# A change to a kernel

A Trainium2 kernel in Tile for eight cores. Each change is traced through the code before it is run; then its result is given, and at the end why.

## The inputs

From the reference program:

~~~python
kernel_name = 'mk_vit_tower_d1_tok_img768_r4_f9647e'
_drawn_inputs = setup_float32
~~~

## The kernel

This version passes the check below.

~~~python
import numpy as np
import concourse.bass as bass
from concourse import mybir
BF = mybir.dt.bfloat16
F32 = mybir.dt.float32
AF = mybir.ActivationFunctionType
OP = mybir.AluOpType
ET = mybir.EngineType
U = 76
G1 = 40
EPS = 1e-5
def input_shard_spec():
    return {"x": (("core_a", "core_b", "hbm"), None, None, None)}
def _consts():
    repa = np.zeros((128, U), np.float32)
    repb = np.zeros((128, U), np.float32)
    eq = np.zeros((128, U), np.float32)
    for im in range(2):
        o = im * G1
        for a in range(36):
            ph, pw = a // 6, a % 6
            (repb if pw >= 3 else repa)[(36 if ph >= 3 else 0) + a, o + a] = 1.0
            repa[72, o + a] = 1.0
            eq[o + a, o + a] = 1.0
    return np.concatenate([repa, repb, eq], axis=1)
def kernel(tc, ins, outs):
    nc = tc.nc
    V, S, P, PE, Y = nc.vector, nc.scalar, nc.gpsimd, nc.tensor, nc.sync
    import ml_dtypes
    cst_d = nc.inline_tensor(_consts().astype(ml_dtypes.bfloat16), name="cst_tab")
    NC = 3 * U
    with tc.sbuf_pool(name="sb", bufs=1) as sb, tc.psum_pool(name="ps", bufs=1) as ps, \
            tc.manual_schedule(engines={ET.PE, ET.Activation, ET.SP, ET.DVE, ET.Pool}):
        def st(shape, dt=BF, name=None):
            return sb.tile(shape, dt, name=name)
        def pt(shape, tag, dt=F32):
            return ps.tile(shape, dt, name=tag, tag=tag)
        def im2(ap):
            return ap.rearrange("p ... (b l) -> p ... b l", b=2)
        S.preload_act_table_set("natural_log_exp_and_others")
        cst = st([128, NC], name="cst")
        xs = st([112, 16 * U], name="xs")
        cw = st([96, 2, 768], name="cw")
        posb = st([73, 384], name="posb")
        wi = st([96, 2, 1025], name="wi")
        wd = st([96, 2], name="wd")
        cwk = st([128, 5, 4], name="cwk")
        cb = st([1, 640], name="cb")
        sc = st([U, 3], name="sc")
        n1 = st([96, 2], name="n1")
        n2 = st([96, 2], name="n2")
        nw = st([128, 3], name="nw")
        wo = st([128, 3, 192], name="wo")
        w1 = st([96, 2, 768], name="w1")
        w2 = st([128, 6, 192], name="w2")
        wg = st([96, 2, 8], name="wg")
        ew1 = st([97, 8, 2, 384], name="ew1")
        ew2 = st([128, 8, 3, 192], name="ew2")
        eb2 = st([8, 192], name="eb2")
        z0 = st([128, 512], name="z0")
        ones = st([128, 128], name="ones")
        V.memset(z0[:], 0.0)
        V.memset(ones[:], 1.0)
        V.memset(xs[0:32, 576:16 * G1], 0.0)
        V.memset(xs[32:64, :], 0.0)
        x = ins["x"]
        cwd = ins["L0_tok_conv_w"][:, :, :, :].rearrange("(a p) c i j -> p a (c i j)", p=96)
        pos = ins["L0_tok_pos_table"][:, :]
        def loadx(q, c, b):
            q.dma_start(out=xs[c * 16:(c + 1) * 16, b * 16 * G1:b * 16 * G1 + 576].rearrange("p (h w) -> p h w", h=6),
                        in_=x[b, c, :, :].rearrange("(ph i) w -> i ph w", i=16))
        Y.dma_start(out=cw[:, 0, :], in_=cwd[:, 0, :])
        Y.dma_start(out=cw[:, 1, :], in_=cwd[:, 1, :])
        for c in (1, 2):
            for b in range(2):
                loadx(Y, c, b)
        Y.dma_start(out=wd[:], in_=ins["L0_attn_in_proj_W"][:, 1024:1025].rearrange("(p c) n -> p (c n)", c=2))
        Y.dma_start(out=n1[:], in_=ins["L0_attn_norm1_w"][:].rearrange("(p c) -> p c", c=2))
        Y.dma_start(out=posb[72:73, 0:192], in_=ins["L0_tok_conv_b"][:].unsqueeze(0))
        Y.dma_start(out=cst[:], in_=cst_d[:, :])
        Y.dma_start(out=sc[:, 0:1], in_=ins["L0_attn_A_log"][:].unsqueeze(0).to_broadcast([U, 1]))
        Y.dma_start(out=sc[:, 2:3], in_=ins["L0_attn_dt_bias"][:].unsqueeze(0).to_broadcast([U, 1]))
        Y.dma_start(out=wi[:], in_=ins["L0_attn_in_proj_W"][:, :].rearrange("(p c) n -> p c n", c=2))
        Y.dma_start(out=cb[:], in_=ins["L0_attn_conv_b"][:].unsqueeze(0))
        Y.dma_start(out=sc[:, 1:2], in_=ins["L0_attn_D"][:].unsqueeze(0).to_broadcast([U, 1]))
        Y.dma_start(out=wo[:], in_=ins["L0_attn_out_proj_W"][:, :].rearrange("(c p) n -> p c n", c=3))
        Y.dma_start(out=nw[:], in_=ins["L0_attn_ssm_norm_w"][:].rearrange("(c p) -> p c", c=3))
        Y.dma_start(out=n2[:], in_=ins["L0_attn_norm2_w"][:].rearrange("(p c) -> p c", c=2))
        Y.dma_start(out=w1[:], in_=ins["L0_attn_mlp_W1"][:, :].rearrange("(p c) n -> p c n", c=2))
        Y.dma_start(out=w2[:], in_=ins["L0_attn_mlp_W2"][:, :].rearrange("(p c) n -> p c n", c=6))
        Y.dma_start(out=wg[:], in_=ins["L0_ffn_Wg"][:, :].rearrange("(p c) n -> p c n", c=2))
        Y.dma_start(out=eb2[:], in_=ins["L0_ffn_b2"][:, :])
        Y.dma_start(out=ew1[96:97, :, 0, :], in_=ins["L0_ffn_b1"][:, :].unsqueeze(0))
        for h in range(2):
            es = slice(4 * h, 4 * h + 4)
            Y.dma_start(out=ew1[0:96, es, :, :], in_=ins["L0_ffn_W1"][es, :, :].rearrange("e (p c) n -> p e c n", c=2))
        for h in range(2):
            es = slice(4 * h, 4 * h + 4)
            Y.dma_start(out=ew2[:, es, :, :], in_=ins["L0_ffn_W2"][es, :, :].rearrange("e (p c) n -> p e c n", c=3))
        loadx(P, 0, 0)
        loadx(P, 0, 1)
        ident = st([128, 128], name="ident")
        P.affine_select(ident[:], ones[:], [[-1, 128]], OP.is_equal, 0.0, base=0, channel_multiplier=1)
        idU = ident[0:U, 0:U]
        P.dma_start(out=cwk[:], in_=ins["L0_attn_conv_w"][:, :].rearrange("(q p) k -> p q k", p=128))
        for o in range(2):
            P.dma_start(out=posb[36 * o:36 * o + 36, :],
                        in_=bass.AP(pos.tensor, o * 32 * 192, [[160 * 192, 6], [5 * 192, 6], [1, 384]]))
        repA = cst[0:73, 0:U]
        repB = cst[0:72, U:2 * U]
        eq = cst[0:U, 2 * U:3 * U]
        bW = pt([128, 512], "bW")
        def warm(n, cols=128):
            for _ in range(n):
                PE.matmul(bW[:, 0:cols], z0[:, 0:128], z0[:, 0:cols], start=True, stop=True, skip_group_check=True)
        mh = st([U, 1], F32, name="mh")
        V.memset(mh[:], -0.5)
        ee = st([U, 1], F32, name="ee")
        V.memset(ee[:], float(np.e))
        epc = st([U, 1], F32, name="epc")
        V.memset(epc[:], EPS)
        ep2 = st([U, 1], F32, name="ep2")
        V.memset(ep2[:], EPS * EPS)
        onf = st([U, 96], F32, name="onf")
        V.memset(onf[:], 1.0)
        xr = st([128, 5, U + 3], name="xr")
        V.memset(xr[:, :, 0:3], 0.0)
        hg = st([128, 8, 3, U], name="hg")
        V.memset(hg[:, :, :, 36:G1], 0.0)
        xF = st([97, 2, U], name="xF")
        V.memset(xF[96:97, :, :], 1.0)
        def pow_rs(a, name):
            r = st([U, 1], F32, name=name)
            P.tensor_tensor(r[:], a, mh[:], OP.pow)
            return r
        def rstd(v, name, scale=1.0, eps=None):
            lv = st([U, 1], F32, name=name + "l")
            S.activation(lv[:], v, AF.Ln, scale=scale, bias=(epc if eps is None else eps)[:, 0:1])
            r = st([U, 1], F32, name=name)
            S.activation(r[:], lv[:], AF.Exp, scale=-0.5)
            return r
        dg = st([128, 5, 4, 128], name="dg")
        cwf = st([128, 5, 4], F32, name="cwf")
        def mkdg(eng, q, ks=range(4)):
            for k in ks:
                if eng is S:
                    S.activation(dg[:, q, k, :], ident[:], AF.Copy, scale=cwf[:, q, k:k + 1])
                else:
                    V.tensor_scalar(dg[:, q, k, :], ident[:], cwk[:, q, k:k + 1], None, OP.mult)
        pws = [pt([128, 8, 96], f"b{h}", BF) for h in range(3)]
        for h in range(3):
            PE.matmul(pws[h][:].rearrange("p j o -> p (j o)").bitcast(F32), z0[:, 0:128], z0[:, 0:384], start=True, stop=True)
        warm(2, 512)
        warm(1)
        wT = st([112, 8, 192], name="wT")
        for a in range(2):
            for j in range(8):
                for u in range(2):
                    bank = pws[0] if a == 0 else pws[1 + j // 4]
                    PE.transpose(bank[u * 64:u * 64 + 48, j, :], cw[:, a, u * 8 + j:768:16], ident[0:96, 0:96])
        warm(5)
        V.tensor_copy(wT[:, :, 0:96], pws[0][0:112, :, :])
        V.tensor_copy(xs[64:112, 0:16 * U - 8], xs[0:48, 8:16 * U])
        V.tensor_copy(cwf[:], cwk[:])
        mkdg(V, 3)
        mkdg(V, 4)
        mkdg(V, 1, range(2))
        S.copy(wT[:, 0:4, 96:192], pws[1][0:112, 0:4, :])
        S.copy(wT[:, 4:8, 96:192], pws[2][0:112, 4:8, :])
        def pdg(q, k):
            P.tensor_scalar(dg[:, q, k, :], ident[:], cwf[:, q, k:k + 1], 1.0, OP.mult, OP.mult)
        scf = st([U, 3], F32, name="scf")
        wdn = st([96, 2], F32, name="wdn")
        P.tensor_tensor(wdn[:], wd[:], n1[:], OP.mult)
        P.tensor_copy(scf[:, 0:1], sc[:, 0:1])
        aexp = st([U, 1], F32, name="aexp")
        P.tensor_tensor(aexp[:], ee[:], scf[:, 0:1], OP.pow)
        nae = st([U, 1], F32, name="nae")
        P.tensor_scalar(nae[:], aexp[:], -1.0, 0.0, OP.mult, OP.add)
        idf = st([U, U], F32, name="idf")
        P.tensor_copy(idf[:], idU)
        P.tensor_copy(scf[:, 2:3], sc[:, 2:3])
        for q_, k_ in ((1, 2), (1, 3), (2, 0)):
            pdg(q_, k_)
        dwd = st([96, 2, 96], name="dwd")
        pwB = pt([U, 2, 96], "b3")
        wB = st([U, 192], name="wB")
        H = pt([U, 192], "bH")
        for i, j in enumerate((0, 1, 2, 3, 4, 5, 6, 7)):
            PE.matmul(H[:], xs[:, j:16 * U:16], wT[:, j, :], start=(i == 0), stop=False)
        PE.matmul(H[:], repB, posb[0:72, 192:384], start=False, stop=False)
        PE.matmul(H[:], repA, posb[0:73, 0:192], start=False, stop=True)
        for c in range(2):
            S.activation(dwd[:, c, :], ident[0:96, 0:96], AF.Copy, scale=wdn[:, c:c + 1])
        mkdg(S, 0, range(0, 3))
        for c in range(2):
            PE.matmul(pwB[:, c, :], ones[0:96, 0:U], dwd[:, c, :], start=True, stop=True)
        S.copy(wB[:].rearrange("t (p c) -> t c p", c=2), pwB[:])
        mkdg(S, 0, range(3, 4))
        warm(8)
        st1 = st([U, 6], F32, name="st1")
        mv1 = st([U, 2], F32, name="mv1")
        V.bn_stats(st1[:], H[:])
        V.bn_aggr(mv1[:], st1[:])
        Hc = st([U, 192], F32, name="Hc")
        S.copy(Hc[:], H[:])
        r2 = rstd(mv1[:, 1:2], "r2", 1.0 + EPS, ep2)
        dm1 = st([U, U], F32, name="dm1")
        P.tensor_scalar(dm1[:], idU, mv1[:, 0:1], -1.0, OP.mult, OP.mult)
        junk0 = st([U, 192], name="junk0")
        sdt = st([U, 1], F32, name="sdt")
        V.scalar_tensor_tensor(junk0[:], Hc[:], mv1[:, 0:1], wB[:], OP.subtract, OP.mult, accum_out=sdt[:])
        d2 = st([U, U], name="d2")
        V.tensor_scalar(d2[:], idU, r2[:, 0:1], None, OP.mult)
        pT = pt([96, 2, U], "b0")
        Hcv = Hc[:].rearrange("t (p c) -> t c p", c=2)
        for c in range(2):
            PE.matmul(pT[:, c, :], Hcv[:, c, :], idf[:], start=(c == 0), stop=False, skip_group_check=True)
        warm(3)
        for c in range(2):
            PE.matmul(pT[:, c, :], onf[:, 0:96], dm1[:], start=False, stop=(c == 1), skip_group_check=True)
        hF = st([96, 2, U], name="hF")
        V.tensor_tensor(hF[:], pT[:], n1[:].unsqueeze(2).to_broadcast([96, 2, U]), OP.mult)
        xep = st([U, 1], F32, name="xep")
        S.activation(xep[:], sdt[:], AF.Exp, scale=r2[:, 0:1], bias=scf[:, 2:3])
        p1 = st([U, 1], F32, name="p1")
        V.tensor_scalar(p1[:], xep[:], 1e38, 1.0, OP.min, OP.add)
        xln = st([U, 1], F32, name="xln")
        S.activation(xln[:], p1[:], AF.Ln)
        xdt = st([U, 1], F32, name="xdt")
        V.tensor_scalar(xdt[:], sdt[:], r2[:, 0:1], scf[:, 2:3], OP.mult, OP.add)
        av = st([U, 1], F32, name="av")
        pdg(2, 1)
        P.tensor_tensor(av[:], p1[:], nae[:], OP.pow)
        dtc = st([U, 1], F32, name="dtc")
        S.preload_act_table_set("silu_and_others")
        pr = pt([128, 5, U], "b2")
        pR2 = pt([128, U], "b1")
        PE.matmul(pR2[:], ones[0:U, 0:128], d2[:], start=True, stop=True)
        warm(3)
        for q in (3, 4):
            for c in range(2):
                PE.matmul(pr[:, q, :], wi[:, c, 384 + q * 128:512 + q * 128], hF[:, c, :], start=(c == 0), stop=(c == 1))
        for q in (0, 1, 2):
            for c in range(2):
                PE.matmul(pr[:, q, :], wi[:, c, 384 + q * 128:512 + q * 128], hF[:, c, :], start=(c == 0), stop=(c == 1))
        pz = pt([128, 3, U], "b3")
        for c3 in range(3):
            for c in range(2):
                PE.matmul(pz[:, c3, :], wi[:, c, c3 * 128:c3 * 128 + 128], hF[:, c, :], start=(c == 0), stop=(c == 1))
        pBC = pt([128, 2, U], "b4")
        for q in range(2):
            PE.matmul(pBC[:, q, :], cb[0:1, 384 + q * 128:512 + q * 128], ones[0:1, 0:U], start=(q == 0), stop=False, skip_group_check=True)
        pX = [None] * 3
        pX[0] = pt([U, 128], "b5")
        PE.matmul(pX[0][:], ones[0:1, 0:U], cb[0:1, 0:128], start=True, stop=False)
        r2B = st([128, U], F32, name="r2B")
        V.tensor_copy(r2B[:], pR2[:])
        V.tensor_tensor(dtc[:], xdt[:], xln[:], OP.max)
        dav = st([U, U], F32, name="dav")
        P.tensor_scalar(dav[:], eq, av[:, 0:1], 1.0, OP.mult, OP.mult)
        ddt = st([U, U], F32, name="ddt")
        P.tensor_scalar(ddt[:], eq, dtc[:, 0:1], 1.0, OP.mult, OP.mult)
        def rb(n):
            return r2B[:].unsqueeze(1).to_broadcast([128, n, U])
        V.tensor_tensor(xr[:, 3:5, 3:], pr[:, 3:5, :], rb(2), OP.mult)
        V.tensor_tensor(xr[:, 0:3, 3:], pr[:, 0:3, :], rb(3), OP.mult)
        mkdg(V, 2, range(2, 4))
        for q in range(2):
            for k in range(4):
                PE.matmul(pBC[:, q, :], dg[:, 3 + q, k, :], xr[:, 3 + q, k:k + U], start=False, stop=(q == 1 and k == 3), skip_group_check=True)
        P.tensor_copy(scf[:, 1:2], sc[:, 1:2])
        dI = st([U, U], name="dI")
        P.tensor_scalar(dI[:], eq, scf[:, 1:2], 1.0, OP.mult, OP.mult)
        sB = st([128, 2, U], name="sB")
        S.activation(sB[:], pBC[:], AF.Silu)
        paB = pt([U, U], "b1")
        for q in range(3):
            if q:
                pX[q] = pt([U, 128], ("b0", "b2")[q - 1])
                PE.matmul(pX[q][:], ones[0:1, 0:U], cb[0:1, q * 128:(q + 1) * 128], start=True, stop=False)
            if q == 2:
                pG = pt([U, U], "b4")
                PE.matmul(pG[:], sB[:, 0, :], sB[:, 1, :], start=True, stop=True)
            for k in range(4):
                PE.matmul(pX[q][:], xr[:, q, k:k + U], dg[:, q, k, :], start=False, stop=(k == 3))
            if q == 0:
                PE.matmul(paB[:], onf[:, 0:U], dav[:], start=True, stop=True)
        zt = st([128, 3, U], name="zt")
        V.tensor_tensor(zt[:], pz[:], rb(3), OP.mult)
        Q = st([U, U], F32, name="Q")
        V.tensor_tensor_scan(Q[:], paB[:], ddt[:], 0.0, OP.mult, OP.add)
        M = st([U, U], name="M")
        V.tensor_tensor(M[:], pG[:], Q[:], OP.mult)
        py = pt([128, 3, U], "b1")
        sX = st([U, 384], name="sX")
        sZ = st([128, 3, U], name="sZ")
        for c in range(3):
            if c == 1:
                S.activation(sZ[:], zt[:], AF.Silu)
            S.activation(sX[:, c * 128:c * 128 + 128], pX[c][:], AF.Silu)
        S.preload_act_table_set("natural_log_exp_and_others")
        warm(4)
        for c in range(3):
            PE.matmul(py[:, c, :], sX[:, c * 128:c * 128 + 128], dI[:], start=True, stop=False)
            PE.matmul(py[:, c, :], sX[:, c * 128:c * 128 + 128], M[:], start=False, stop=True)
        warm(5)
        g = st([128, 3, U], name="g")
        V.tensor_tensor(g[:], py[:], sZ[:], OP.mult)
        sq = st([128, 3, U], name="sq")
        V.tensor_tensor(sq[:], g[:], g[:], OP.mult)
        nwf = st([128, 3], F32, name="nwf")
        P.tensor_copy(nwf[:], nw[:])
        wop = st([128, 3, 192], name="wop")
        for c in range(3):
            P.tensor_scalar(wop[:, c, :], wo[:, c, :], nwf[:, c:c + 1], 1.0, OP.mult, OP.mult)
        a1 = st([U, 1], F32, name="a1")
        P.tensor_scalar(a1[:], mv1[:, 1:2], 1.0, EPS, OP.mult, OP.add)
        r1 = pow_rs(a1[:], "r1")
        iot = st([U, 8], F32, name="iot")
        P.iota(iot[:], [[1, 8]], base=0, channel_multiplier=0, allow_small_or_imprecise_dtypes=True)
        u = st([U, 192], name="u")
        V.tensor_scalar(u[:], Hc[:], mv1[:, 0:1], r1[:, 0:1], OP.subtract, OP.mult)
        pmo = pt([U, 192], "b3")
        pss = pt([U, 1], "b5")
        for c in range(3):
            if c == 2:
                for k in range(3):
                    PE.matmul(pss[:], sq[:, k, :], ones[:, 0:1], start=(k == 0), stop=(k == 2))
            PE.matmul(pmo[:], g[:, c, :], wop[:, c, :], start=(c == 0), stop=(c == 2))
        wgs = pt([96, 8], "b0")
        for c in range(2):
            PE.matmul(wgs[:], ones[0:96, 0:96], wg[:, c, :], start=(c == 0), stop=(c == 1))
        warm(11)
        r3 = rstd(pss[:], "r3", 1.0 / 384)
        v = st([U, 192], name="v")
        V.scalar_tensor_tensor(v[:], pmo[:], r3[:, 0:1], u[:], OP.mult, OP.add)
        junk = st([U, 192], name="junk")
        svv = st([U, 1], F32, name="svv")
        S.activation(junk[:], v[:], AF.Square, scale=float(192 ** -0.5), accum_out=svv[:])
        r4 = rstd(svv[:], "r4")
        S.preload_act_table_set("gelu_and_others")
        pR = pt([96, 2, U], "b4")
        vv = v[:].rearrange("t (p c) -> t c p", c=2)
        for c in range(2):
            PE.matmul(pR[:, c, :], vv[:, c, :], idU, start=True, stop=True)
        warm(6)
        rF = st([96, 2, U], name="rF")
        V.tensor_tensor(rF[:], pR[:], n2[:].unsqueeze(2).to_broadcast([96, 2, U]), OP.mult)
        d4 = st([U, U], name="d4")
        V.tensor_scalar(d4[:], idU, r4[:, 0:1], None, OP.mult)
        wgc = st([96, 2, 8], F32, name="wgc")
        for c in range(2):
            V.scalar_tensor_tensor(wgc[:, c, :], wgs[:], -1.0 / 192, wg[:, c, :], OP.mult, OP.add)
        gm = st([128, 6, U], name="gm")
        pms = []
        pR4 = pt([128, U], "b2")
        for h in range(2):
            pm = pt([128, 3, U], f"b{5 - 5 * h}")
            pms.append(pm)
            for k in range(3):
                c6 = 3 * h + k
                for c in range(2):
                    PE.matmul(pm[:, k, :], w1[:, c, c6:768:6], rF[:, c, :], start=(c == 0), stop=(c == 1))
            if h == 0:
                PE.matmul(pR4[:], ones[0:U, 0:128], d4[:], start=True, stop=True)
        r4B = st([128, U], F32, name="r4B")
        V.tensor_copy(r4B[:], pR4[:])
        pmr = st([128, 6, U], name="pmr")
        for h in range(2):
            V.tensor_tensor(pmr[:, 3 * h:3 * h + 3, :], pms[h][:], r4B[:].unsqueeze(1).to_broadcast([128, 3, U]), OP.mult)
            S.activation(gm[:, 3 * h:3 * h + 3, :], pmr[:, 3 * h:3 * h + 3, :], AF.Gelu)
        S.preload_act_table_set("natural_log_exp_and_others")
        warm(10)
        for c6 in range(6):
            PE.matmul(H[:], gm[:, c6, :], w2[:, c6, :], start=False, stop=(c6 == 5), skip_group_check=True)
        st2 = st([U, 6], F32, name="st2")
        mv2 = st([U, 2], F32, name="mv2")
        half = st([8, 8, 128], name="half")
        P.memset(half[:], 0.5)
        sel = st([8, 8, 128], name="sel")
        P.affine_select(sel[:], half[:], [[-1, 8], [0, 128]], OP.is_equal, 0.0, base=0, channel_multiplier=1)
        eb2h = st([8, 192], name="eb2h")
        P.tensor_scalar(eb2h[:], eb2[:], 0.5, 1.0, OP.mult, OP.mult)
        V.bn_stats(st2[:], H[:])
        h32 = st([U, 192], F32, name="h32")
        V.tensor_copy(h32[:], H[:])
        V.bn_aggr(mv2[:], st2[:])
        r5 = rstd(mv2[:, 1:2], "r5")
        S.preload_act_table_set("gelu_and_others")
        ph32 = pt([96, 2, U], "b2")
        h32v = h32[:].rearrange("t (p c) -> t c p", c=2)
        warm(8)
        for c in range(2):
            PE.transpose(ph32[:, c, :], h32v[:, c, :], idf[:])
        hc2 = st([U, 192], name="hc2")
        V.tensor_scalar(hc2[:], h32[:], mv2[:, 0:1], None, OP.subtract)
        d5 = st([U, U], name="d5")
        V.tensor_scalar(d5[:], idU, r5[:, 0:1], None, OP.mult)
        hT = st([96, 2, U], F32, name="hT")
        V.tensor_copy(hT[:], ph32[:])
        pL = pt([96, 2, U], "b4")
        hc2v = hc2[:].rearrange("t (p c) -> t c p", c=2)
        warm(8)
        for c in range(2):
            PE.matmul(pL[:, c, :], hc2v[:, c, :], d5[:], start=True, stop=True)
        V.tensor_copy(xF[0:96, :, :], pL[:])
        r5h = st([U, 1], F32, name="r5h")
        V.tensor_scalar(r5h[:], r5[:], 0.5, None, OP.mult)
        pg = pt([U, 8], "b3")
        for c in range(2):
            PE.matmul(pg[:], hT[:, c, :], wgc[:, c, :], start=(c == 0), stop=(c == 1))
        warm(3)
        m8 = st([U, 8], F32, name="m8")
        V.max(m8[:], pg[:])
        dm = st([U, 2], F32, name="dm")
        V.tensor_tensor(dm[:], m8[:, 0:2], bass.AP(m8[:].tensor, m8[:].offset + 1, [m8[:].ap[0], [-1, 2]]), OP.subtract)
        i8 = st([U, 8], mybir.dt.uint32, name="i8")
        V.max_index(i8[:], m8[:], pg[:])
        msk = st([U, 2, 8], F32, name="msk")
        V.tensor_tensor(msk[:], iot[:].unsqueeze(1).to_broadcast([U, 2, 8]), i8[:, 0:2].unsqueeze(2).to_broadcast([U, 2, 8]), OP.is_equal)
        thg = st([U, 2], F32, name="thg")
        S.activation(thg[:], dm[:], AF.Tanh, scale=r5h[:, 0:1])
        gw = st([U, 2, 8], name="gw")
        V.scalar_tensor_tensor(gw[:], thg[:].unsqueeze(2).to_broadcast([U, 2, 8]), 1.0, msk[:], OP.add, OP.mult)
        he = st([128, 8, 3, 2, 36], name="he")
        gT = st([8, U], name="gT")
        def real(ap):
            return bass.AP(ap.tensor, ap.offset, [*ap.ap[:-1], [G1, 2], [1, 36]])
        def up(q):
            ph = pt([128, 2, 3, 72], ("b5", "b0", "b1", "bW")[q])
            for e2_ in range(2):
                e = 2 * q + e2_
                for c3 in range(3):
                    PE.matmul(ph[:, e2_, c3, :], ew1[0:97, e, 0, c3:384:3], real(xF[0:97, 0, :]), start=True, stop=False)
                    PE.matmul(ph[:, e2_, c3, :], ew1[0:96, e, 1, c3:384:3], real(xF[0:96, 1, :]), start=False, stop=True)
            S.activation(he[:, 2 * q:2 * q + 2, :, :, :], ph[:].rearrange("p e c (b l) -> p e c b l", b=2), AF.Gelu)
        pBs = []
        up(0)
        up(1)
        pgT = pt([8, U], "b3")
        for k in range(2):
            PE.matmul(pgT[:], gw[:, k, :], idU, start=(k == 0), stop=(k == 1))
        V.tensor_copy(gT[:], pgT[:])
        up(2)
        for h in range(2):
            pB = pt([128, 4, 2, 36], ("b2", "b4")[h])
            pBs.append(pB)
            for e in range(4):
                PE.matmul(pB[:, e, :, :], sel[:, 4 * h + e, :], real(gT[:, :]), start=True, stop=True)
            if h == 0:
                up(3)
        PE.matmul(H[:], gT[:], eb2h[:], start=False, stop=False, skip_group_check=True)
        for e in range(8):
            V.tensor_tensor(real(hg[:, e, :, :]), he[:, e, :, :, :], pBs[e // 4][:, e % 4, :, :].unsqueeze(1).to_broadcast([128, 3, 2, 36]), OP.mult)
            for c3 in range(3):
                PE.matmul(H[:], hg[:, e, c3, :], ew2[:, e, c3, :], start=False, stop=(e == 7 and c3 == 2), skip_group_check=True)
        mine = st([U, 192], name="mine")
        V.tensor_copy(mine[:], H[:])
        every = st([U // 2, 8, 384], name="every")
        with tc.collective(replica_groups=[list(range(8))], shared_outs=[every[:]], sems=1) as cc:
            (recv,) = cc.sems
            cc.remote_dma_broadcast_einops(every[:], mine[:], remote_sem=recv, repeat="R (q two) f -> S q R (two f)", sizes={"two": 2})
            cc.wait_inc(recv, 16, acquire=[every[:]])
        for b, q in ((0, Y), (1, Y)):
            q.dma_start(out=outs[0][b:16:2, :, :].rearrange("r (q two) d -> q r (two d)", two=2),
                        in_=every[G1 // 2 * b:G1 // 2 * b + 18, :, :])
~~~

## The check

Each version is built for the chip and then run in the instruction-level simulator with its race detector on. The run must end, and the outputs must be finite and agree with the reference within bounds. A version can fail by a data race, a semaphore race, a deadlock, NaN or inf, wrong values, a read of memory that it has not written, or a refusal by the build. The simulator fills memory that was never written with NaN and refuses most reads of bytes that still belong to an earlier tile. Tile gives a tile its slot at its first write; tiles of one tag take their slots in the order in which the code first writes them, while other ready work may be reordered; a deadlock over slots is found when the kernel is built.

## Change 1, to the kernel above

~~~diff
--- before.py
+++ after.py
@@ -102,7 +102,7 @@
         ident = st([128, 128], name="ident")
         P.affine_select(ident[:], ones[:], [[-1, 128]], OP.is_equal, 0.0, base=0, channel_multiplier=1)
         idU = ident[0:U, 0:U]
-        P.dma_start(out=cwk[:], in_=ins["L0_attn_conv_w"][:, :].rearrange("(q p) k -> p q k", p=128))
+        S.dma_start(out=cwk[:], in_=ins["L0_attn_conv_w"][:, :].rearrange("(q p) k -> p q k", p=128))
         for o in range(2):
             P.dma_start(out=posb[36 * o:36 * o + 36, :],
                         in_=bass.AP(pos.tensor, o * 32 * 192, [[160 * 192, 6], [5 * 192, 6], [1, 384]]))
@@ -161,27 +161,25 @@
         warm(5)
         V.tensor_copy(wT[:, :, 0:96], pws[0][0:112, :, :])
         V.tensor_copy(xs[64:112, 0:16 * U - 8], xs[0:48, 8:16 * U])
-        V.tensor_copy(cwf[:], cwk[:])
+        P.tensor_copy(cwf[:], cwk[:])
         mkdg(V, 3)
         mkdg(V, 4)
-        mkdg(V, 1, range(2))
+        mkdg(V, 1)
         S.copy(wT[:, 0:4, 96:192], pws[1][0:112, 0:4, :])
         S.copy(wT[:, 4:8, 96:192], pws[2][0:112, 4:8, :])
         def pdg(q, k):
             P.tensor_scalar(dg[:, q, k, :], ident[:], cwf[:, q, k:k + 1], 1.0, OP.mult, OP.mult)
         scf = st([U, 3], F32, name="scf")
         wdn = st([96, 2], F32, name="wdn")
-        P.tensor_tensor(wdn[:], wd[:], n1[:], OP.mult)
-        P.tensor_copy(scf[:, 0:1], sc[:, 0:1])
-        aexp = st([U, 1], F32, name="aexp")
-        P.tensor_tensor(aexp[:], ee[:], scf[:, 0:1], OP.pow)
-        nae = st([U, 1], F32, name="nae")
-        P.tensor_scalar(nae[:], aexp[:], -1.0, 0.0, OP.mult, OP.add)
         idf = st([U, U], F32, name="idf")
         P.tensor_copy(idf[:], idU)
-        P.tensor_copy(scf[:, 2:3], sc[:, 2:3])
-        for q_, k_ in ((1, 2), (1, 3), (2, 0)):
-            pdg(q_, k_)
+        pdg(2, 0)
+        P.tensor_tensor(wdn[:], wd[:], n1[:], OP.mult)
+        for k in range(1, 4):
+            pdg(2, k)
+        aexp = st([U, 1], F32, name="aexp")
+        nae = st([U, 1], F32, name="nae")
+        mkdg(S, 0, range(2))
         dwd = st([96, 2, 96], name="dwd")
         pwB = pt([U, 2, 96], "b3")
         wB = st([U, 192], name="wB")
@@ -192,11 +190,13 @@
         PE.matmul(H[:], repA, posb[0:73, 0:192], start=False, stop=True)
         for c in range(2):
             S.activation(dwd[:, c, :], ident[0:96, 0:96], AF.Copy, scale=wdn[:, c:c + 1])
-        mkdg(S, 0, range(0, 3))
+        mkdg(S, 0, range(2, 4))
+        S.activation(aexp[:], sc[:, 0:1], AF.Exp)
+        P.tensor_scalar(nae[:], aexp[:], -1.0, 0.0, OP.mult, OP.add)
+        P.tensor_copy(scf[:, 2:3], sc[:, 2:3])
         for c in range(2):
             PE.matmul(pwB[:, c, :], ones[0:96, 0:U], dwd[:, c, :], start=True, stop=True)
         S.copy(wB[:].rearrange("t (p c) -> t c p", c=2), pwB[:])
-        mkdg(S, 0, range(3, 4))
         warm(8)
         st1 = st([U, 6], F32, name="st1")
         mv1 = st([U, 2], F32, name="mv1")
@@ -230,7 +230,6 @@
         xdt = st([U, 1], F32, name="xdt")
         V.tensor_scalar(xdt[:], sdt[:], r2[:, 0:1], scf[:, 2:3], OP.mult, OP.add)
         av = st([U, 1], F32, name="av")
-        pdg(2, 1)
         P.tensor_tensor(av[:], p1[:], nae[:], OP.pow)
         dtc = st([U, 1], F32, name="dtc")
         S.preload_act_table_set("silu_and_others")
@@ -265,7 +264,6 @@
             return r2B[:].unsqueeze(1).to_broadcast([128, n, U])
         V.tensor_tensor(xr[:, 3:5, 3:], pr[:, 3:5, :], rb(2), OP.mult)
         V.tensor_tensor(xr[:, 0:3, 3:], pr[:, 0:3, :], rb(3), OP.mult)
-        mkdg(V, 2, range(2, 4))
         for q in range(2):
             for k in range(4):
                 PE.matmul(pBC[:, q, :], dg[:, 3 + q, k, :], xr[:, 3 + q, k:k + U], start=False, stop=(q == 1 and k == 3), skip_group_check=True)
~~~

### Trace

1. The hunks, in order.
   - Hunk 1: the `cwk` load moves from `P.dma_start` to `S.dma_start`. Destination is [128, 5, 4] bf16.
   - Hunk 2: the `cwf` cast moves from V to P. `mkdg(V, 1)` now covers k 0..3. P fills `dg[:, 2, 0..3]`. The `scf[:, 0:1]` copy and the `pow` that made `aexp` go. `scf[:, 2:3]` and `nae` move later. S gets `mkdg(S, 0, range(2))`.
   - Hunk 3: S does q=0, k=2,3, then `aexp` by Exp from `sc[:, 0:1]`. P then does `nae` and the `scf[:, 2:3]` copy. The late k=3 of q=0 goes.
   - Hunk 4: `pdg(2, 1)` before `av` goes.
   - Hunk 5: `mkdg(V, 2, range(2, 4))` goes.
   - No PSUM tile, tag, shape or explicit semaphore changes.

2. Is the DMA on S legal? The Trainium skill's DMA page gives HWDGE to DMAs issued from SP or ACT, for plain copies without cast or accumulate. Tile `cwk` comes from `st`, so its dtype is BF; the case turns on whether the input is also bf16. `_drawn_inputs = setup_float32` raises that question. However, the other inputs, `cw`, `wi`, `n1`, go through `Y.dma_start` into bf16 tiles, and SP is also HWDGE, which cannot cast. `cwk` itself came by P, which could cast. Could only `L0_attn_conv_w` be float32? `posb` is filled from both queues: P brings `pos`, Y brings `L0_tok_conv_b`. `xs` likewise gets `ins["x"]` through both Y and P, so the choice of P there is not about casting. The sibling `L0_attn_conv_b` goes by Y into bf16 `cb`. The input dtypes are not printed; nothing shown makes this one tensor differ.

3. Shape of that DMA: the partition dim is outermost on both sides, 128 on the slowest dim, so 16 engines. Runs are four bf16, 8 bytes, giving 128*5 = 640 runs, 40 per engine. That is far under 65,535. It is not a transpose.

4. Coverage of `dg`, 5 x 4 blocks.
   - q=3 and q=4: `mkdg(V, 3)`, `mkdg(V, 4)`, k 0..3 each.
   - q=1: `mkdg(V, 1)` with the default `range(4)`, k 0..3. The earlier P blocks (1,2) and (1,3) are gone, so there is no double write.
   - q=2: `pdg(2, 0)`, then `for k in range(1, 4)`, k 1, 2, 3. The removed `pdg(2, 1)` and V k=2,3 are covered.
   - q=0: S with `range(2)`, then `range(2, 4)`.
   - Twenty blocks in all, each written once, and every one of them stands in the code ahead of the `pBC` and `pX` matmuls that read `dg`.

5. Who writes `cwf` before its readers? `P.tensor_copy(cwf[:], cwk[:])` precedes every `pdg` on P and `mkdg(S, 0, range(2))` in the code. It reads `cwk`, whose load is traced earlier. Tile derives that wait on the DMA. Pool copies SBUF to SBUF, bf16 to float32, which `P.tensor_copy(scf[:, 0:1], sc[:, 0:1])` already did in kind. V's `mkdg` branch reads `cwk` itself, not `cwf`, so V does not depend on P's `cwf` copy there.

6. A warning in the GPSIMD page: consecutive Pool instructions are no barrier between Q7 cores. `cwf[p]` is written and read on the same partition p, 16 partitions per core, so the same core does both. The reads on S are cross-engine and are ordered by Tile's semaphores, since the tiles are pool tiles and the access history is tracked.

7. The removed `scf[:, 0:1]`: does anything still read it? The old reader was the `aexp` `pow`, also removed. Remaining reads are `scf[:, 2:3]` in `xep` and `xdt`, and `scf[:, 1:2]` in `dI`. Column 2 is written by `P.tensor_copy(scf[:, 2:3], sc[:, 2:3])`, traced before both readers. Column 1 is written before `dI`. Column 0 stays unwritten and unread, so no NaN leaves it. `ee` is written and no longer read, which harms nothing.

8. `S.activation(aexp[:], sc[:, 0:1], AF.Exp)`: input [U, 1] bf16, output [U, 1] float32. The active set at that point is from `S.preload_act_table_set("natural_log_exp_and_others")`, which holds exp; Copy is filler in every set. The switch to silu comes later. Without bias or scale the form matches `S.activation(xln[:], p1[:], AF.Ln)`. The value e^A_log equals the old `ee ** scf`, up to spline error of at most a few hundred ULP, near 1e-5 relative. `nae` is then -e^A_log, and `av = p1 ** nae` is unchanged in meaning.

9. Does the new S-to-P order close a cycle? `manual_schedule` names all five engines, so code order per engine is assumed.
   - S: preload, `cwk` DMA, two `wT` copies, q=0 k 0,1 (waits P `cwf`), `dwd` (waits P `wdn`), q=0 k 2,3, `aexp` (waits Y's `sc`), `wB` (waits PE `pwB`), `Hc`.
   - P: `cwf` (waits S's DMA, issued at the front), `idf`, `pdg(2, 0)`, `wdn` (waits Y), `pdg` 1..3, `nae` (waits S `aexp`), `scf`, `dm1`.
   - Up to `aexp`, S needs P only up to `wdn`, which lies before P's wait on `aexp`. `aexp` waits on nothing from P beyond that. No cycle.

10. PE and V in the same region. PE runs H from `wT` (S copies, ahead of S's new wait on P's `cwf`) and V's copy, `xs` and `posb`; then `pwB` after `dwd`. `dwd` does not wait on H. V runs `wT`, `xs`, three `mkdg`, then `bn_stats` of H. V's first block waits for `cwk`, whose issuer S waits for no data before issuing. `posb` on P no longer sits behind the `cwk` load. The loop is open.

11. PSUM tags: `pwB` on b3 and H on bH are written in the same code order as before. The bank accesses of S and V are the same instructions, and the moved ones touch only SBUF. The H group's first matmul keeps its start flag.

12. Removed blocks and their waits: V's `mkdg(V, 2, ...)` sat between the `xr` writes and nothing; `pX[2]` now waits on P for q=2, done long before. The removed `pdg(2, 1)` in front of `av` leaves `av` waiting on `p1` from V and `nae` from P, both tracked. No buffer is freed by either.

13. New operands: S scale `cwf[:, q, k:k + 1]` is float32 [128, 1], the form S used before. `pdg` operands are unchanged. SBUF growth is nil, as no tile is added.

14. Weighing. Coverage, writers and waits close. The riskiest new access is S reading `cwf` written by P from an S-issued load; `P.tensor_copy(cwf[:], cwk[:])` standing ahead of `mkdg(S, 0, range(2))` closes it. A residual doubt is the unprinted dtype of `L0_attn_conv_w`. The version is expected to pass.

Verdict before the run: it passes the check (chance of passing: 92 in 100).

### Result

The version passed the check.

## Why change 1 passed

A near version read memory that it had not written, or went out of bounds:

~~~text
concourse.bass_interp.WorkerFailure: Worker process crashed during simulation: 1 (exit code 1), 2 (exit code 1), 3 (exit code 1), 4 (exit code 1), 5 (exit code 1), 6 (exit code 1), 7 (exit code 1), 8 (exit code 1)
Worker 1 raised RuntimeError: Attempt to read data for sbuf tensor aexp_254 (id: 42) accessed memory that's uninitialized
(The other workers' errors are in this exception's `raised`, and on stderr.)
~~~

From that version to this one:

~~~diff
--- before.py
+++ after.py
@@ -180,6 +180,4 @@
         aexp = st([U, 1], F32, name="aexp")
         nae = st([U, 1], F32, name="nae")
-        P.tensor_scalar(nae[:], aexp[:], -1.0, 0.0, OP.mult, OP.add)
-        P.tensor_copy(scf[:, 2:3], sc[:, 2:3])
         mkdg(S, 0, range(2))
         dwd = st([96, 2, 96], name="dwd")
@@ -195,4 +193,6 @@
         mkdg(S, 0, range(2, 4))
         S.activation(aexp[:], sc[:, 0:1], AF.Exp)
+        P.tensor_scalar(nae[:], aexp[:], -1.0, 0.0, OP.mult, OP.add)
+        P.tensor_copy(scf[:, 2:3], sc[:, 2:3])
         for c in range(2):
             PE.matmul(pwB[:, c, :], ones[0:96, 0:U], dwd[:, c, :], start=True, stop=True)
~~~

The easiest place to break was the move of `aexp` from Pool to the activation engine. Its writer, `S.activation(aexp[:], sc[:, 0:1], AF.Exp)`, now stands well below the old `pow`, next to the `dwd` scaling. Its reader, `P.tensor_scalar(nae[:], aexp[:], -1.0, 0.0, OP.mult, OP.add)`, runs on another engine, and it must be traced after the writer. In the passing version it stands directly below it, and Tile records the read-after-write and adds the wait.

The near version left the reader above `mkdg(S, 0, range(2))`, ahead of the only write of `aexp`. A dependency is tracked from accesses already traced, so that read had no writer to wait for. The message names the tensor: "sbuf tensor aexp_254 ... uninitialized". The reading instruction is not named, but `nae` is the only reader of `aexp` in the code. The lines that differ move that read, and the `scf[:, 2:3]` copy with it, below the write.

The rule comes from the code's order and Tile's access history, with the message as confirmation. The rest also closes: all 20 blocks of `dg` are written once, `cwf` is written before its readers, and `scf[:, 2:3]` precedes `xep` and `xdt`. A run on a chip: not run.

The trace in hindsight. Step 9 decided it, by listing "`nae` (waits S `aexp`)" after the S write. Step 8 checked the operand and table of that write but not that its reader is traced later, and step 14 named `cwf` as the riskiest access where the near run shows `aexp`. Step 12 is false: it says the removed block "sat between the `xr` writes and nothing", but on V the next instruction is `V.tensor_tensor(zt[:], pz[:], rb(3), OP.mult)`. The block counts recount to 20, and 640 runs over 16 engines give 40. Step 2 rested on unprinted input dtypes; the pass settles that the S load builds and that its values agree.

To carry over. When a change moves the producer of a small tile to another engine and further down the code, check that every reader of that tile is also written below the new producer, since Tile only waits on writes already traced.
